# Gated cross-attention followed by shared and top-2 routed expert feed-forward

A Trainium2 kernel in raw Bass, and a series of changes to it. Each change is traced through the code, then its result is given.

The first Block loads weights and builds masks and selectors. The second runs a `Fori` over `B` on every engine: gated cross-attention, normalisation and the shared experts, with `un` and `base` stored to DRAM. A routing Block then ranks the experts per token and scatters each token's two copies into tiles of 512 rows; the next Block runs the `NT` tiles through their experts in two buffer slots, and the last gathers and sums. Engines are ordered by counted semaphores whose wait values are written in the loop variable, and `Steps` makes an engine wait for its own previous instruction.

## The inputs

The reference program's inputs, by name, type and shape:

~~~text
x: float32 [8, 512, 256]
ctx_1024: float32 [8, 512, 256]
L0_xattn_igate_w: float32 [8, 768]
L0_xattn_igate_b: float32 [8]
L0_xattn_fgate_w: float32 [8, 768]
L0_xattn_fgate_b: float32 [8]
L0_xattn_ln_scale: float32 [256]
L0_ffn_g_shared: float32 [256]
L0_ffn_W1_s: float32 [2, 256, 1024]
L0_ffn_b1_s: float32 [2, 1024]
L0_ffn_W2_s: float32 [2, 1024, 256]
L0_ffn_b2_s: float32 [2, 256]
L0_ffn_g_routed: float32 [256]
L0_ffn_W1_r: float32 [8, 256, 1024]
L0_ffn_b1_r: float32 [8, 1024]
L0_ffn_W2_r: float32 [8, 1024, 256]
L0_ffn_b2_r: float32 [8, 256]
L0_ffn_centroids: float32 [256, 8]
~~~

## The kernel

This version passes the check below. Parts that the changes do not touch are left out, as marked.

~~~python
import concourse.bass as bass
from concourse import mybir
from contextlib import ExitStack
fp32 = mybir.dt.float32
bf16 = mybir.dt.bfloat16
i32 = mybir.dt.int32
ALU = mybir.AluOpType
ACT = mybir.ActivationFunctionType
AX = mybir.AxisListType
P = 128
LN_EPS = 1e-5
RMS_EPS = 1.1920928955078125e-07
NORM_EPS = 1e-6
MASKED = -1.0e30
def xattn_moe_kernel(nc, x, ctxt, ig_w, ig_b, fg_w, fg_b, ln_scale, g_s, W1_s, b1_s, W2_s, b2_s,
                     g_r, W1_r, b1_r, W2_r, b2_r, centroids, out):
    B, S, D = x.shape
    NH = ig_w.shape[0]
    DH = D // NH
    J = S // P
    KD = D // P
    HG = NH // KD
    NS, _, HID = W1_s.shape
    NE = W1_r.shape[0]
    M = HID // P
    VW = DH + 1
    HW = HG * VW
    PW = 3 * VW
    VPAD = 2
    C = B * J
    T = 512
    TJ = T // P
    TOPK = 2
    NT = (B * S * TOPK + NE * (T - 1)) // T
    NL = B * S // T
    SCALE = float(DH) ** -0.5
    IG, FG, TR = 0, 32, 64
    xs_dram = nc.dram_tensor("sorted_tokens", [NT * T, D], fp32).ap()
    ys_dram = nc.dram_tensor("sorted_outputs", [NT * T, D], fp32).ap()
    un_dram = nc.dram_tensor("normed_tokens", [B * S, D], fp32).ap()
    base_dram = nc.dram_tensor("residual_and_shared", [B * S, D], fp32).ap()
# ... lines 42 to 51 left out
    with whole:
        def sb(stack, name, shape, dt=fp32):
            return stack.enter_context(nc.sbuf_tensor(name, shape, dt))
        def sem(name):
            return whole.enter_context(nc.semaphore(name))
        psum = [whole.enter_context(nc.psum_tensor(f"bank{i}", [P, 512], fp32)) for i in range(8)]
# ... lines 58 to 61 left out
        tile_expert = sb(whole, "tile_expert", [P, NT], i32)
        zeros = sb(whole, "zeros", [P, D])
        stage_a = ExitStack()
        A = lambda name, shape, dt=fp32: sb(stage_a, name, shape, dt)
# ... lines 66 to 81 left out
        eps = A("eps", [P, 2])
        exp_rhs = A("exp_rhs", [40, J, NH, P])
        exp_lhs = A("exp_lhs", [40, S])
        rows = A("rows", [72, S])
        frow = A("frow", [40, 5, S])
# ... lines 87 to 100 left out
        NPAIR = J * (J - 1) // 2
# ... lines 102 to 116 left out
        s_load = sem("s_load")
        s_const = sem("s_const")
        s_cpre = sem("s_cpre")
        s_gwT = sem("s_gwT")
        with nc.Block() as block:
            @block.sync
            def _(sp):
                sp.wait_ge(s_cpre, 1)
                loads = [
                    (gw_nat[IG:IG + NH, :], ig_w), (gw_nat[FG:FG + NH, :], fg_w),
                    (ig_bias[:, :], ig_b.rearrange("(h o) -> h o", o=1)),
                    (fg_bias[FG:FG + NH, :], fg_b.rearrange("(h o) -> h o", o=1)),
                    (lnsc[:, :], ln_scale.rearrange("(o d) -> o d", o=1).to_broadcast([P, D])),
                    (cent[:, :, :], centroids.rearrange("(k p) e -> p k e", p=P)),
                    (w1s[:, :, :, :], W1_s.rearrange("e (k p) h -> p e k h", p=P)),
                    (w2s[:, :, :, :], W2_s.rearrange("e (m p) d -> p e m d", p=P)),
                    (b2s2[:, :, :], b2_s.rearrange("(o e) d -> o e d", o=1).to_broadcast([P, NS, D])),
                ]
                with nc.allow_non_contiguous_dma(reason="small transposed vectors"):
                    for n, (dst, src) in enumerate(loads):
                        sp.dma_start(dst, src).then_inc(s_load, 16)
                    sp.dma_start(gs_col[:, :], g_s.rearrange("(k p) -> p k", p=P)).then_inc(s_load, 16)
                    for e in range(NS):
                        sp.dma_start(b1s[:, e, :], b1_s[e, :].rearrange("(m p) -> p m", p=P)).then_inc(s_load, 16)
                sp.wait_ge(s_load, 16 * (len(loads) + 1 + NS))
            @block.gpsimd
            def _(pool):
                nc.gpsimd.memset(ident[:, :], 0.0)
                nc.gpsimd.memset(negsel[:, :], 0.0)
                nc.gpsimd.memset(causal[:, :], 0.0)
                nc.gpsimd.memset(headmask[:, :], 1.0)
                nc.gpsimd.memset(exp_lhs[:, :], 0.0)
                nc.gpsimd.memset(rows[:, :], 0.0)
                nc.gpsimd.memset(blockmask[:, :, :], SCALE)
                nc.gpsimd.memset(exp_rhs[:, :, :, :], 0.0)
                nc.gpsimd.memset(vaug[:, :, :, :], 1.0)
                nc.gpsimd.memset(zrow[:, :], 0.0)
                nc.gpsimd.memset(eps[:, 0:1], LN_EPS)
                nc.gpsimd.memset(eps[:, 1:2], RMS_EPS).then_inc(s_const, 1)
                pool.wait_ge(s_const, 1)
                nc.gpsimd.affine_select(out=ident[:, :], in_=ident[:, :], compare_op=ALU.not_equal, fill=1.0,
                                        base=0, pattern=[[-1, P]], channel_multiplier=1)
                nc.gpsimd.affine_select(out=negsel[:, :], in_=negsel[:, :], compare_op=ALU.not_equal, fill=-1.0,
                                        base=0, pattern=[[-1, NH]], channel_multiplier=1)
                nc.gpsimd.affine_select(out=causal[:, :], in_=causal[:, :], compare_op=ALU.is_ge, fill=MASKED,
                                        base=0, pattern=[[1, P]], channel_multiplier=-1)
                nc.gpsimd.affine_select(out=headmask[:, :], in_=headmask[:, :], compare_op=ALU.is_ge, fill=0.0,
                                        base=0, pattern=[[-DH, HG]], channel_multiplier=1)
                nc.gpsimd.affine_select(out=blockmask[:, :, :], in_=blockmask[:, :, :], compare_op=ALU.is_ge,
                                        fill=0.0, base=0, pattern=[[-DH, HG], [0, VW]], channel_multiplier=1)
                nc.gpsimd.memset(exp_lhs[0:NH, :], 1.0).then_inc(s_const, 1)
                pool.wait_ge(s_const, 2)
                nc.gpsimd.affine_select(out=headmask[:, :], in_=headmask[:, :], compare_op=ALU.is_ge, fill=0.0,
                                        base=DH - 1, pattern=[[DH, HG]], channel_multiplier=-1)
                nc.gpsimd.affine_select(out=blockmask[:, :, :], in_=blockmask[:, :, :], compare_op=ALU.is_ge,
                                        fill=0.0, base=DH - 1, pattern=[[DH, HG], [0, VW]], channel_multiplier=-1)
                for j in range(J):
                    nc.gpsimd.affine_select(out=exp_rhs[:, j, :, :], in_=exp_rhs[:, j, :, :],
                                            compare_op=ALU.not_equal, fill=1.0, base=FG,
                                            pattern=[[1, NH], [0, P]], channel_multiplier=-1)
                nc.gpsimd.tensor_copy(identb[:, :], ident[:, :]).then_inc(s_const, 1)
            @block.vector
            def _(dve):
                nc.vector.memset(gw_nat, 0.0).then_inc(s_cpre, 1)
                nc.vector.memset(zeros[:, :], 0.0)
                dve.wait_ge(s_load, 16 * 12)
                nc.vector.tensor_tensor(b2s[:, :], b2s2[:, 0, :], b2s2[:, 1, :], ALU.add)
                dve.wait_ge(s_gwT, 1)
                pv = psum[0][:, 0:6 * 40].rearrange("p (n g) -> p n g", g=40)
                nc.vector.tensor_copy(gate_w[:, :, :], pv[:, 0:2 * KD, :]).then_inc(s_cpre, 1)
                dve.wait_ge(s_cpre, 2)
                nc.vector.tensor_tensor(gate_w[:, KD:2 * KD, :], gate_w[:, KD:2 * KD, :], pv[:, 2 * KD:3 * KD, :],
                                        ALU.add).then_inc(s_cpre, 1)
            @block.tensor
            def _(pe):
                pe.wait_ge(s_load, 16 * 12)
                pe.wait_ge(s_const, 3)
                for n in range(3 * KD):
                    last = nc.tensor.transpose(psum[0][:, n * 40:(n + 1) * 40], gw_nat[:, n * P:(n + 1) * P],
                                               ident[0:40, 0:40])
                last.then_inc(s_gwT, 1)
        s_x, s_c = sem("s_x"), sem("s_c")
        s_un_out, s_base_out = sem("s_un_out"), sem("s_base_out")
        xc_free = sem("xc_free")
        stats = sem("stats")
        rsq = sem("rsq")
        act = sem("act")
        chain = sem("chain")
        q_ready, tr_done, qcT_ready, qmask_ready = sem("q_ready"), sem("tr_done"), sem("qcT_ready"), sem("qmask_ready")
        gates_done, logsig_ready, rows_ready, lhs_ready = sem("gates_done"), sem("logsig_ready"), sem("rows_ready"), sem("lhs_ready")
        rhs_ready, cols_done, earg_ready, eexp_ready = sem("rhs_ready"), sem("cols_done"), sem("earg_ready"), sem("eexp_ready")
        vaug_ready, wv_ready, state_done, state_ready = sem("vaug_ready"), sem("wv_ready"), sem("state_done"), sem("state_ready")
        exp_done, score_done, decay_ready, ct_ready = sem("exp_done"), sem("score_done"), sem("decay_ready"), sem("ct_ready")
        inter_done, pv_done, hn_ready = sem("inter_done"), sem("pv_done"), sem("hn_ready")
        x1_ready, u_ready, un_ready = sem("x1_ready"), sem("u_ready"), sem("un_ready")
        unT_done, unT_ready, xs_ready, logit_done = sem("unT_done"), sem("unT_ready"), sem("xs_ready"), sem("logit_done")
        logit_read = sem("logit_read")
        up_done, gelu_done, down_done, base_ready = sem("up_done"), sem("gelu_done"), sem("down_done"), sem("base_ready")
        def wait_apart(engine, semaphore, value):
            value = engine.snap(value)
            engine.wait_ge(s_const, 3)
            engine.wait_ge(semaphore, value)
        class Steps:
            def __init__(self, engine, semaphore, i, n):
                self.engine, self.semaphore, self.first, self.n, self.k = engine, semaphore, i * n, n, 0
            def done(self, instruction, alone=False):
                self.k += 1
                instruction.then_inc(self.semaphore, 1)
                (wait_apart if alone else type(self.engine).wait_ge)(self.engine, self.semaphore, self.first + self.k)
            def end(self):
                assert self.k == self.n, self.k
        with nc.Block() as block:
            @block.sync
            def _(sp):
                with sp.Fori(0, B) as b:
                    wait_apart(sp, xc_free, b + 1)
                    sp.dma_start(xb[:, :, :], x_v[bass.ds(b, 1)].rearrange("b p j d -> (b p) j d")).then_inc(s_x, 16)
                    sp.dma_start(cb[:, :, :], c_v[bass.ds(b, 1)].rearrange("b p j d -> (b p) j d")).then_inc(s_c, 16)
                    wait_apart(sp, un_ready, b + 1)
                    sp.dma_start(un_v[bass.ds(b, 1)].rearrange("b p j d -> (b p) j d"), un[:, :, :]).then_inc(s_un_out, 16)
                    wait_apart(sp, base_ready, b + 1)
                    sp.dma_start(base_v[bass.ds(b, 1)].rearrange("b p j d -> (b p) j d"), base[:, :, :]).then_inc(s_base_out, 16)
                    sp.wait_ge(s_un_out, 16 * b + 16)
                    wait_apart(sp, s_base_out, 16 * b + 16)
            @block.gpsimd
            def _(pool):
                with pool.Fori(0, B) as b:
                    pool.wait_ge(s_c, 16 * b + 16)
                    wait_apart(pool, xc_free, b + 1)
                    nc.gpsimd.tensor_copy(vaug[:, :, 0:NH, 0:DH], cb[:, :, :].rearrange("p j (h e) -> p j h e", e=DH)
                                          ).then_inc(vaug_ready, 1)
                    wait_apart(pool, qcT_ready, J * b + J)
                    for g in range(KD):
                        for r in range(HG):
                            last = nc.gpsimd.tensor_scalar(qmask[:, g, r, :], qcT[:, g, :], headmask[:, r:r + 1], None,
                                                           ALU.mult)
                    last.then_inc(qmask_ready, 1)
                    pool.wait_ge(rows_ready, b + 1)
                    for j in range(J):
                        last = nc.gpsimd.tensor_tensor(
                            exp_rhs[0:NH, j, :, :], negsel[:, :].unsqueeze(2).to_broadcast([NH, NH, P]),
                            rows[0:NH, j * P:(j + 1) * P].unsqueeze(1).to_broadcast([NH, NH, P]), ALU.mult)
                    last.then_inc(rhs_ready, 1)
                    pool.wait_ge(eexp_ready, b + 1)
                    n = 0
                    for j in range(J - 1):
                        for i in range(j + 1):
                            w = eexp[:, (i * (J - 1) + j) * NH:(i * (J - 1) + j + 1) * NH]
                            last = nc.gpsimd.tensor_tensor(wv[:, n, :, :], vaug[:, i, 0:NH, :],
                                                           w.unsqueeze(2).to_broadcast([P, NH, VW]), ALU.mult)
                            n += 1
                    last.then_inc(wv_ready, 1)
            @block.scalar
            def _(sc):
                with sc.Fori(0, B) as b:
                    own = Steps(sc, act, b, 12)
                    def rsqrt(k, src, col, scale):
                        sc.wait_ge(stats, 3 * b + k + 1)
                        own.done(nc.scalar.activation(nw[:, 1, :], src, ACT.Ln, bias=eps[:, col:col + 1], scale=scale))
                        nc.scalar.activation(nw[:, 0, :], nw[:, 1, :], ACT.Exp, scale=-0.5).then_inc(rsq, 1)
                    rsqrt(0, mv[:, :, 1], 0, 1.0)
                    for j in range(J):
                        sc.wait_ge(tr_done, J * b + j + 1)
                        nc.scalar.copy(qcT[:, :, j * P:(j + 1) * P],
                                       psum[2 + j][:, :].rearrange("p (k s) -> p k s", s=P)).then_inc(qcT_ready, 1)
                    sc.wait_ge(gates_done, b + 1)
                    own.done(nc.scalar.activation(frow[FG:FG + NH, 0, :], psum[6][FG:FG + NH, :], ACT.Abs,
                                                  bias=fg_bias[FG:FG + NH, :]))
                    own.done(nc.scalar.activation(frow[FG:FG + NH, 1, :], frow[FG:FG + NH, 0, :], ACT.Exp, scale=-1.0))
                    nc.scalar.activation(frow[FG:FG + NH, 2, :], frow[FG:FG + NH, 1, :], ACT.Ln, bias=1.0
                                         ).then_inc(logsig_ready, 1)
                    sc.wait_ge(rows_ready, b + 1)
                    nc.scalar.copy(exp_lhs[FG:FG + NH, :], rows[FG:FG + NH, :]).then_inc(lhs_ready, 1)
                    sc.wait_ge(earg_ready, b + 1)
                    nc.scalar.activation(eexp[:, :], earg[:, :], ACT.Exp).then_inc(eexp_ready, 1)
# ... lines 292 to 319 left out
                            nc.scalar.activation(hT[:, e % 2, m, :], psum[n % 2][:, :], ACT.Gelu,
                                                 bias=b1s[:, e, m:m + 1]).then_inc(gelu_done, 1)
                    own.end()
            @block.vector
            def _(dve):
                nc.vector.memset(junk[:, 0:1], 0.0).then_inc(xc_free, 1)
                with dve.Fori(0, B) as b:
                    own = Steps(dve, chain, b, 39)
                    ts, tt, stt = nc.vector.tensor_scalar, nc.vector.tensor_tensor, nc.vector.scalar_tensor_tensor
                    def moments(src, k):
                        for j in range(J):
                            last = nc.vector.bn_stats(bn6[:, j, :], src[:, j, :])
                        own.done(last, alone=True)
                        for j in range(J):
                            last = nc.vector.bn_aggr(mv[:, j, :], bn6[:, j, :])
                        last.then_inc(stats, 1)
                        dve.wait_ge(stats, 3 * b + k + 1)
                    def refine(k, v, e, scale):
                        own.done(ts(nw[:, 2, :], v, scale, e, ALU.mult, ALU.add))
                        dve.wait_ge(rsq, 4 * b + k + 1)
                        own.done(tt(nw[:, 3, :], nw[:, 0, :], nw[:, 0, :], ALU.mult))
                        own.done(stt(nw[:, 2, :], nw[:, 3, :], -0.5, nw[:, 2, :], ALU.mult, ALU.mult))
                        own.done(stt(nw[:, 3, :], nw[:, 2, :], 1.5, nw[:, 0, :], ALU.add, ALU.mult))
                    def normed(dst, src):
                        for j in range(J):
                            last = ts(dst[:, j, :], src[:, j, :], mv[:, j, 0:1], nw[:, 3, j:j + 1],
                                      ALU.subtract, ALU.mult)
                        return last
# ... lines 348 to 352 left out
                    dve.wait_ge(logsig_ready, b + 1)
                    own.done(ts(frow[FG:FG + NH, 3, :], psum[6][FG:FG + NH, :], fg_bias[FG:FG + NH, :], 0.0,
                                ALU.add, ALU.min))
                    own.done(tt(frow[FG:FG + NH, 4, :], frow[FG:FG + NH, 3, :], frow[FG:FG + NH, 2, :], ALU.subtract))
                    own.done(nc.vector.tensor_tensor_scan(cs[:, :], zrow[FG:FG + NH, :], frow[FG:FG + NH, 4, :], 0.0,
                                                          ALU.add, ALU.add))
                    own.done(stt(rows[FG:FG + NH, :], psum[6][IG:IG + NH, :], ig_bias[:, :], cs[:, :],
                                 ALU.add, ALU.subtract))
                    own.done(nc.vector.tensor_tensor_scan(rows[0:NH, :], rows[FG:FG + NH, :], rows[FG:FG + NH, :],
                                                          -3.0e38, ALU.max, ALU.max))
                    tt(rows[TR:TR + NH, :], cs[:, :], rows[0:NH, :], ALU.add).then_inc(rows_ready, 1)
# ... lines 364 to 367 left out
                    NW = (J - 1) * (J - 1) * NH
                    for i in range(J - 1):
                        ev = earg[:, i * (J - 1) * NH:(i + 1) * (J - 1) * NH].rearrange("p (j h) -> p j h", h=NH)
                        last = tt(ev, nm, cv[:, i:i + 1, FG:FG + NH].to_broadcast([P, J - 1, NH]), ALU.add)
                    rv = earg[:, NW:NW + (J - 1) * NH].rearrange("p (j h) -> p j h", h=NH)
                    stt(rv, cv[:, 1:J, 0:NH], -1.0, nm, ALU.mult, ALU.subtract)
# ... lines 374 to 383 left out
                    for j in range(J):
# ... lines 385 to 396 left out
                        for g in range(KD):
                            pvv = psum[5 + g][:, 0:HG * PW].rearrange("p (h e) -> p h e", e=PW)[:, :, 0:VW]
                            dst = hn[:, j, g * HG:(g + 1) * HG, :]
                            if j > 0:
                                last = tt(dst, dst, pvv, ALU.add)
                            else:
                                last = nc.vector.tensor_copy(dst, pvv)
                        last.then_inc(hn_ready, 1)
# ... lines 405 to 415 left out
                    own.done(tt(qn[:, :, :], qn[:, :, :], lnsc[:, :].unsqueeze(1).to_broadcast([P, J, D]), ALU.mult))
                    tt(x1[:, :, :], qn[:, :, :], xb[:, :, :], ALU.add).then_inc(x1_ready, 1)
                    dve.wait_ge(x1_ready, b + 1)
                    nc.vector.memset(junk[:, 0:1], 0.0).then_inc(xc_free, 1)
                    moments(x1, 2)
                    refine(2, mv[:, :, 1], LN_EPS, 1.0)
# ... lines 422 to 426 left out
                    for j in range(J):
                        last = ts(un[:, j, :], hh[:, j, :], nw[:, 3, j:j + 1], None, ALU.mult)
                    last.then_inc(un_ready, 1)
                    own.done(nc.vector.reciprocal(nw[:, 2, :], nw[:, 3, :]))
                    own.done(tt(base[:, :, :], base[:, :, :], b2s[:, :].unsqueeze(1).to_broadcast([P, J, D]), ALU.add))
# ... lines 432 to 439 left out
                    for h in range(2):
                        last = tt(base[:, 2 * h:2 * h + 2, :], base[:, 2 * h:2 * h + 2, :],
                                  psum[6 + h][:, :].rearrange("p (j d) -> p j d", d=D), ALU.add)
                    last.then_inc(base_ready, 1)
                    dve.wait_ge(s_base_out, 16 * b + 16)
                    dve.wait_ge(s_un_out, 16 * b + 16)
                    own.end()
            @block.tensor
            def _(pe):
                with pe.Fori(0, B) as b:
                    mm, tr = nc.tensor.matmul, nc.tensor.transpose
                    pe.wait_ge(q_ready, b + 1)
                    pe.wait_ge(s_c, 16 * b + 16)
                    for j in range(J):
# ... lines 454 to 457 left out
                        last.then_inc(tr_done, 1)
                    pe.wait_ge(qcT_ready, J * b + J)
                    for k in range(2 * KD):
                        last = mm(psum[6][0:40, :], gate_w[:, k, :], qcT[:, k, :], start=k == 0, stop=k == 2 * KD - 1)
# ... lines 462 to 465 left out
                    pe.wait_ge(rhs_ready, b + 1)
                    mm(psum[7][:, J * 72:J * 72 + (J - 1) * NH], exp_lhs[0:NH, 0:P], exp_rhs[0:NH, 0:J - 1, :, P - 1],
                       start=True, stop=True).then_inc(cols_done, 1)
                    pe.wait_ge(wv_ready, b + 1)
                    for g in range(KD):
# ... lines 471 to 479 left out
                    for j in range(J):
# ... lines 481 to 503 left out
                        last.then_inc(pv_done, 1)
                    pe.wait_ge(un_ready, b + 1)
                    for k in range(KD):
                        for j in range(J):
# ... lines 508 to 532 left out
                    last.then_inc(down_done, 1)
                    pe.wait_ge(base_ready, b + 1)
                    pe.wait_ge(logit_read, b + 1)
        stage_a.close()
        stage_r = ExitStack()
        R = lambda name, shape, dt=fp32: sb(stage_r, name, shape, dt)
# ... lines 539 to 552 left out
        count = R("count", [P, NE])
        first = R("first", [P, NE])
        ntile = R("ntile", [P, NE])
        ends = R("ends", [P, NE])
# ... lines 557 to 564 left out
        NX = 4
# ... lines 566 to 575 left out
        ROWS_FILL = NT * T // P
        with nc.Block() as block:
            @block.sync
            def _(sp):
                sp.dma_start(xs_dram.rearrange("(p n) d -> p n d", p=P),
                             zeros[:, :].unsqueeze(1).to_broadcast([P, ROWS_FILL, D])).then_inc(s_fill, 16)
                for c in range(C):
                    if c >= NX:
                        sp.wait_ge(s_scat[c % NX], 32 * (c // NX))
                    sp.dma_start(xrow[:, c % NX, :], un_c[c]).then_inc(s_row[c % NX], 16)
            @block.gpsimd
            def _(pool):
                nc.gpsimd.memset(ones[:, :], 1.0)
                nc.gpsimd.memset(tri[:, :], 1.0)
                nc.gpsimd.memset(zc[:, :], 0.0)
                nc.gpsimd.memset(earlier[:, :, :], 1.0)
                nc.gpsimd.iota(limits[:, :], pattern=[[T, NL]], base=0, channel_multiplier=0,
                               allow_small_or_imprecise_dtypes=True)
                nc.gpsimd.iota(numbers[:, :], pattern=[[1, NT]], base=0, channel_multiplier=0,
                               allow_small_or_imprecise_dtypes=True).then_inc(r_const, 1)
                pool.wait_ge(r_const, 1)
                nc.gpsimd.affine_select(out=tri[:, :], in_=tri[:, :], compare_op=ALU.is_gt, fill=0.0, base=0,
                                        pattern=[[1, P]], channel_multiplier=-1)
                nc.gpsimd.affine_select(out=earlier[:, :, :], in_=earlier[:, :, :], compare_op=ALU.is_gt, fill=0.0,
                                        base=0, pattern=[[1, NE], [-1, NE]], channel_multiplier=0).then_inc(r_const, 1)
                pool.wait_ge(r_slots, 1)
                pool.wait_ge(s_fill, 16)
                for c in range(C):
                    pool.wait_ge(s_row[c % NX], 16 * (c // NX + 1))
                    for k in range(TOPK):
                        nc.gpsimd.indirect_dma_start(
                            out=xs_dram, out_offset=bass.IndirectOffsetOnAxis(ap=slots[:, k, c:c + 1], axis=0),
                            in_=xrow[:, c % NX, :], in_offset=None).then_inc(s_scat[c % NX], 16)
                for i in range(NX):
                    pool.wait_ge(s_scat[i], 32 * (C // NX))
            @block.scalar
            def _(sc):
                nc.scalar.activation(tmp[:, :, :], logits[:, :, :], ACT.Exp, scale=-1.0).then_inc(r_exp, 1)
            @block.tensor
            def _(pe):
                pe.wait_ge(r_const, 2)
                pe.wait_ge(r_sel, 1)
                nc.tensor.matmul(psum[0][:, 0:NE * C], tri[:, :], sel[:, :, :].rearrange("p e c -> p (e c)"),
                                 start=True, stop=True)
                nc.tensor.matmul(psum[1][:, 0:NE * C], ones[:, :], sel[:, :, :].rearrange("p e c -> p (e c)"),
                                 start=True, stop=True).then_inc(r_cnt, 1)
            @block.vector
            def _(dve):
                own = Steps(dve, r_chain, 0, 37)
                ts, tt, stt = nc.vector.tensor_scalar, nc.vector.tensor_tensor, nc.vector.scalar_tensor_tensor
                dve.wait_ge(r_exp, 1)
                own.done(ts(tmp[:, :, :], tmp[:, :, :], 1.0, None, ALU.add))
                own.done(nc.vector.reciprocal(prob[:, :, :], tmp[:, :, :]))
                dve.wait_ge(r_const, 2)
                pf = prob[:, :, :].unsqueeze(2).to_broadcast([P, C, NE, NE])
                pe_ = prob[:, :, :].unsqueeze(3).to_broadcast([P, C, NE, NE])
                ca = cmp_a[:, :, :].rearrange("p (c e) f -> p c e f", e=NE)
                cbv = cmp_b[:, :, :].rearrange("p (c e) f -> p c e f", e=NE)
                own.done(tt(ca, pf, pe_, ALU.is_gt))
                own.done(tt(cbv, pf, pe_, ALU.is_equal))
                own.done(tt(cbv, cbv, earlier[:, :, :].unsqueeze(1).to_broadcast([P, C, NE, NE]), ALU.mult))
                own.done(tt(cmp_a[:, :, :], cmp_a[:, :, :], cmp_b[:, :, :], ALU.add))
                own.done(nc.vector.tensor_reduce(rank[:, :, :].rearrange("p c e -> p (c e)"), cmp_a[:, :, :], AX.X, ALU.add))
                for k in range(TOPK):
                    own.done(ts(pick[:, k, :, :], rank[:, :, :], float(k), None, ALU.is_equal))
                tt(sel[:, :, :].rearrange("p e c -> p c e"), pick[:, 0, :, :], pick[:, 1, :, :], ALU.add).then_inc(r_sel, 1)
                own.done(nc.vector.tensor_reduce(tmp2[:, :], prob[:, :, :], AX.X, ALU.add))
                own.done(nc.vector.reciprocal(tmp2[:, :], tmp2[:, :]))
                for k in range(TOPK):
                    own.done(tt(tmp[:, :, :], pick[:, k, :, :], prob[:, :, :], ALU.mult))
                    own.done(nc.vector.tensor_reduce(gates[:, k, :], tmp[:, :, :], AX.X, ALU.add))
                    own.done(tt(gates[:, k, :], gates[:, k, :], tmp2[:, :], ALU.mult))
                dve.wait_ge(r_cnt, 1)
                own.done(nc.vector.tensor_copy(total[:, :], psum[1][:, 0:NE * C]))
                own.done(nc.vector.tensor_tensor_scan(upto[:, :], zc[:, :], total[:, :], 0.0, ALU.add, ALU.add))
                own.done(tt(total[:, :], upto[:, :], total[:, :], ALU.subtract))
                own.done(tt(pos[:, :, :].rearrange("p e c -> p (e c)"), total[:, :], psum[0][:, 0:NE * C], ALU.add))
                tv = total[:, :].rearrange("p (e c) -> p e c", c=C)
                uv = upto[:, :].rearrange("p (e c) -> p e c", c=C)
                own.done(nc.vector.tensor_copy(first[:, :], tv[:, :, 0]))
                own.done(tt(count[:, :], uv[:, :, C - 1], first[:, :], ALU.subtract))
                own.done(tt(over[:, :, :], count[:, :].unsqueeze(2).to_broadcast([P, NE, NL]),
                            limits[:, :].unsqueeze(1).to_broadcast([P, NE, NL]), ALU.is_gt))
                own.done(nc.vector.tensor_reduce(ntile[:, :], over[:, :, :], AX.X, ALU.add))
                own.done(nc.vector.tensor_tensor_scan(ends[:, :], zc[:, 0:NE], ntile[:, :], 0.0, ALU.add, ALU.add))
                own.done(tt(delta[:, :], ends[:, :], ntile[:, :], ALU.subtract))
                own.done(stt(delta[:, :], delta[:, :], float(T), first[:, :], ALU.mult, ALU.subtract))
                own.done(tt(pos[:, :, :], pos[:, :, :], delta[:, :].unsqueeze(2).to_broadcast([P, NE, C]), ALU.add))
                for k in range(TOPK):
                    own.done(tt(tmp[:, :, :], pick[:, k, :, :], pos[:, :, :].rearrange("p e c -> p c e"), ALU.mult))
                    own.done(nc.vector.tensor_reduce(slotf[:, k, :], tmp[:, :, :], AX.X, ALU.add))
                own.done(tt(owner[:, :, :], numbers[:, :].unsqueeze(2).to_broadcast([P, NT, NE]),
                            ends[:, :].unsqueeze(1).to_broadcast([P, NT, NE]), ALU.is_ge))
                own.done(nc.vector.tensor_reduce(ownerf[:, :], owner[:, :, :], AX.X, ALU.add))
                own.done(ts(ownerf[:, :], ownerf[:, :], float(NE - 1), None, ALU.min))
                own.done(nc.vector.tensor_copy(tile_expert[:, :], ownerf[:, :]))
                nc.vector.tensor_copy(slots[:, :, :], slotf[:, :, :]).then_inc(r_slots, 1)
                own.end()
# ... lines 674 to 677 left out
        w1 = [Cc(f"w1_{i}", [P, KD, HID]) for i in range(2)]
        w2 = [Cc(f"w2_{i}", [P, M, D]) for i in range(2)]
        b1 = [Cc(f"b1_{i}", [P, M]) for i in range(2)]
        b2 = [Cc(f"b2_{i}", [P, D]) for i in range(2)]
        xt = [Cc(f"xt_{i}", [P, TJ, D]) for i in range(2)]
        xT = [Cc(f"xT_{i}", [P, KD, T]) for i in range(2)]
        hid = [Cc(f"hid_{i}", [P, M, T]) for i in range(2)]
        yt = [Cc(f"yt_{i}", [P, TJ, D]) for i in range(2)]
        s_gr = sem("s_gr")
        t_load = [[sem(f"t_load{i}_{n}") for n in range(5)] for i in range(2)]
        t_tr, t_xT, t_up, t_gelu, t_down, t_y = (sem(n) for n in ("t_tr", "t_xT", "t_up", "t_gelu", "t_down", "t_y"))
        t_out = [sem(f"t_out{i}") for i in range(2)]
        w1_v = W1_r.rearrange("e (k p) h -> e p k h", p=P)
        w2_v = W2_r.rearrange("e (m p) d -> e p m d", p=P)
        b1_v = b1_r.rearrange("e (m p) -> e p m", p=P)
        PAIRS = NT // 2
        def tiles(engine, body):
            for i in range(2):
                body(i, i, 0)
            with engine.Fori(1, PAIRS) as r:
                for i in range(2):
                    body(2 * r + i, i, r)
            if NT % 2:
                body(NT - 1, 0, PAIRS)
        with nc.Block() as block:
            @block.sync
            def _(sp):
                with nc.allow_non_contiguous_dma(reason="a column per half"):
                    sp.dma_start(gr_col[:, :], g_r.rearrange("(k p) -> p k", p=P)).then_inc(s_gr, 16)
                def body(n, i, half):
                    e = sp.value_load(tile_expert[0:1, bass.ds(n, 1)], min_val=0, max_val=NE - 1)
                    if not (isinstance(half, int) and half == 0):
                        wait_apart(sp, t_y, n - 1)
                    sp.dma_start(xt[i][:, :, :], xs_v[bass.ds(n, 1)].rearrange("n p j d -> (n p) j d")).then_inc(t_load[i][0], 16)
                    sp.dma_start(w1[i][:, :, :], w1_v[bass.ds(e, 1)].rearrange("e p k h -> (e p) k h")).then_inc(t_load[i][1], 16)
                    with nc.allow_non_contiguous_dma(reason="a bias column per hidden chunk"):
                        sp.dma_start(b1[i][:, :], b1_v[bass.ds(e, 1)].rearrange("e p m -> (e p) m")).then_inc(t_load[i][2], 16)
                    sp.dma_start(w2[i][:, :, :], w2_v[bass.ds(e, 1)].rearrange("e p m d -> (e p) m d")).then_inc(t_load[i][3], 16)
                    sp.dma_start(b2[i][:, :], b2_r[bass.ds(e, 1), :].to_broadcast([P, D])).then_inc(t_load[i][4], 16)
                tiles(sp, body)
            @block.tensor
            def _(pe):
                def body(n, i, half):
                    pe.wait_ge(t_load[i][0], 16 * half + 16)
                    for k in range(KD):
                        for j in range(TJ):
                            last = nc.tensor.transpose(psum[4 + k][:, j * P:(j + 1) * P], xt[i][:, j, k * P:(k + 1) * P],
                                                       ident[:, :])
                    last.then_inc(t_tr, 1)
                    pe.wait_ge(t_xT, n + 1)
                    pe.wait_ge(t_load[i][1], 16 * half + 16)
                    for m in range(M):
                        if m >= 2:
                            pe.wait_ge(t_gelu, M * n + m - 1)
                        for k in range(KD):
                            last = nc.tensor.matmul(psum[m % 2][:, :], w1[i][:, k, m * P:(m + 1) * P], xT[i][:, k, :],
                                                    start=k == 0, stop=k == KD - 1)
                        last.then_inc(t_up, 1)
                    pe.wait_ge(t_load[i][3], 16 * half + 16)
                    pe.wait_ge(t_gelu, M * n + M)
                    for j in range(TJ):
                        for m in range(M):
                            last = nc.tensor.matmul(psum[6 + j // 2][:, (j % 2) * D:(j % 2 + 1) * D],
                                                    hid[i][:, m, j * P:(j + 1) * P], w2[i][:, m, :],
                                                    start=m == 0, stop=m == M - 1)
                    last.then_inc(t_down, 1)
                    pe.wait_ge(t_y, n + 1)
                tiles(pe, body)
            @block.scalar
            def _(sc):
                def body(n, i, half):
                    sc.wait_ge(t_load[i][2], 16 * half + 16)
                    for m in range(M):
                        sc.wait_ge(t_up, M * n + m + 1)
                        nc.scalar.activation(hid[i][:, m, :], psum[m % 2][:, :], ACT.Gelu, bias=b1[i][:, m:m + 1]
                                             ).then_inc(t_gelu, 1)
                    sc.wait_ge(t_y, n + 1)
                    sc.dma_start(ys_v[bass.ds(n, 1)].rearrange("n p j d -> (n p) j d"), yt[i][:, :, :]).then_inc(t_out[i], 16)
                tiles(sc, body)
                sc.wait_ge(t_out[0], 16 * (NT - PAIRS))
                sc.wait_ge(t_out[1], 16 * PAIRS)
            @block.vector
            def _(dve):
                dve.wait_ge(s_gr, 16)
                def body(n, i, half):
                    dve.wait_ge(t_tr, n + 1)
                    for k in range(KD):
                        last = nc.vector.tensor_scalar(xT[i][:, k, :], psum[4 + k][:, :], gr_col[:, k:k + 1], None, ALU.mult)
                    last.then_inc(t_xT, 1)
                    dve.wait_ge(t_down, n + 1)
                    dve.wait_ge(t_load[i][4], 16 * half + 16)
                    if not (isinstance(half, int) and half == 0):
                        dve.wait_ge(t_out[i], 16 * half)
                    for h in range(2):
                        last = nc.vector.tensor_tensor(
                            yt[i][:, 2 * h:2 * h + 2, :], psum[6 + h][:, :].rearrange("p (j d) -> p j d", d=D),
                            b2[i][:, :].unsqueeze(1).to_broadcast([P, 2, D]), ALU.add)
                    last.then_inc(t_y, 1)
                tiles(dve, body)
        stage_c.close()
        stage_d = ExitStack()
        NB = 4
        bs = sb(stage_d, "bs", [P, NB, D])
        ya = sb(stage_d, "ya", [P, TOPK, NB, D])
        yo = sb(stage_d, "yo", [P, NB, D])
        d_base = [sem(f"d_base{i}") for i in range(NB)]
        d_y = [sem(f"d_y{i}") for i in range(NB)]
        d_sum, d_res = sem("d_sum"), sem("d_res")
        d_out = [sem(f"d_out{i}") for i in range(NB)]
        with nc.Block() as block:
            @block.sync
            def _(sp):
                for c in range(C):
                    if c >= NB:
                        sp.wait_ge(d_res, c - NB + 1)
                    sp.dma_start(bs[:, c % NB, :], base_c[c]).then_inc(d_base[c % NB], 16)
            @block.gpsimd
            def _(pool):
                for c in range(C):
                    if c >= NB:
                        pool.wait_ge(d_res, c - NB + 1)
                    for k in range(TOPK):
                        nc.gpsimd.indirect_dma_start(
                            out=ya[:, k, c % NB, :], out_offset=None, in_=ys_dram,
                            in_offset=bass.IndirectOffsetOnAxis(ap=slots[:, k, c:c + 1], axis=0)).then_inc(d_y[c % NB], 16)
            @block.vector
            def _(dve):
                for c in range(C):
                    i = c % NB
                    dve.wait_ge(d_base[i], 16 * (c // NB + 1))
                    dve.wait_ge(d_y[i], 32 * (c // NB + 1))
                    nc.vector.scalar_tensor_tensor(bs[:, i, :], ya[:, 0, i, :], gates[:, 0, c:c + 1], bs[:, i, :],
                                                   ALU.mult, ALU.add).then_inc(d_sum, 1)
                    dve.wait_ge(d_sum, c + 1)
                    if c >= NB:
                        dve.wait_ge(d_out[i], 16 * (c // NB))
                    nc.vector.scalar_tensor_tensor(yo[:, i, :], ya[:, 1, i, :], gates[:, 1, c:c + 1], bs[:, i, :],
                                                   ALU.mult, ALU.add).then_inc(d_res, 1)
            @block.scalar
            def _(sc):
                for c in range(C):
                    sc.wait_ge(d_res, c + 1)
                    sc.dma_start(out_c[c], yo[:, c % NB, :]).then_inc(d_out[c % NB], 16)
                for i in range(NB):
                    sc.wait_ge(d_out[i], 16 * (C // NB))
        stage_d.close()
_INS = ['x', 'ctx_1024', 'L0_xattn_igate_w', 'L0_xattn_igate_b', 'L0_xattn_fgate_w', 'L0_xattn_fgate_b',
        'L0_xattn_ln_scale', 'L0_ffn_g_shared', 'L0_ffn_W1_s', 'L0_ffn_b1_s', 'L0_ffn_W2_s', 'L0_ffn_b2_s',
        'L0_ffn_g_routed', 'L0_ffn_W1_r', 'L0_ffn_b1_r', 'L0_ffn_W2_r', 'L0_ffn_b2_r', 'L0_ffn_centroids']
def kernel(**inputs):
    import numpy as _np
    import concourse.bacc as _bacc
    from concourse import mybir as _mybir
    from concourse.bass_utils import run_bass_kernel_spmd as _run
    nc = _bacc.Bacc("TRN2", target_bir_lowering=False, num_devices=1)
    arrays, args = {}, []
    for name in _INS:
        a = _np.ascontiguousarray(inputs[name])
        arrays[f"in_{name}_dram"] = a
        args.append(nc.dram_tensor(f"in_{name}_dram", a.shape, _mybir.dt.from_np(a.dtype), kind="ExternalInput").ap())
    o = nc.dram_tensor("out_0_dram", inputs['x'].shape, _mybir.dt.float32, kind="ExternalOutput").ap()
# ... lines 839 to 842 left out
~~~

## The check

Each version is built for the chip and then run in the instruction-level simulator with its race detector on. The run must end, and the outputs must be finite and agree with the reference within bounds. A version can fail by a data race (a PSUM bank conflict among them), a semaphore race, a deadlock, NaN or inf, wrong values, a read of memory that it has not written, or a refusal by the build. The simulator fills memory that was never written with NaN and refuses most reads of bytes that still belong to an earlier tile.

## Change 1, to the kernel above

~~~diff
--- before.py
+++ after.py
@@ -212,10 +212,10 @@
         unT_done, unT_ready, xs_ready, logit_done = sem("unT_done"), sem("unT_ready"), sem("xs_ready"), sem("logit_done")
         logit_read = sem("logit_read")
         up_done, gelu_done, down_done, base_ready = sem("up_done"), sem("gelu_done"), sem("down_done"), sem("base_ready")
+        passed = sem("passed")
         def wait_apart(engine, semaphore, value):
-            value = engine.snap(value)
-            engine.wait_ge(s_const, 3)
             engine.wait_ge(semaphore, value)
+            engine.sem_inc(passed, 1)
         class Steps:
             def __init__(self, engine, semaphore, i, n):
                 self.engine, self.semaphore, self.first, self.n, self.k = engine, semaphore, i * n, n, 0
~~~

In `wait_apart`, the `snap` of the value and the wait on `s_const` are removed, and the engine now increments a new semaphore, `passed`, after its wait. Two things are to be checked: whether `passed` may be incremented by several engines with no order among them, and whether each wait in `wait_apart` uses the current iteration's value without `snap`.

`wait_apart` is called by sync, by gpsimd and, through `alone=True` in `moments`, by vector. Each call adds 1 to `passed`. The name first exists in this diff, and no line of the diff waits on it, so no engine's progress depends on the order or the sum of these additions.

The values are `b + 1`, `J * b + J`, `16 * b + 16`, `n - 1` and `self.first + self.k`, which is 39 times `b` plus `k`. Each is an expression in the loop variable, or a constant in the odd last tile, and the kernel above already waits on such values without `snap`, as in `sp.wait_ge(s_un_out, 16 * b + 16)` and in the plain branch of `Steps.done`. In trip `b`, `xc_free` must reach `b + 1`: one memset before the loop plus one in each earlier trip.

The dropped wait on `s_const` leaves the constants ordered. The tensor engine runs `pe.wait_ge(s_const, 3)` before the transposes that raise `s_gwT`; vector runs `dve.wait_ge(s_gwT, 1)` before it first raises `xc_free`; sync and gpsimd both wait on `xc_free`.

Verdict: it passes the check.

Result: the version passed the check.

## Change 2, to the kernel above

~~~diff
--- before.py
+++ after.py
@@ -212,40 +212,45 @@
         unT_done, unT_ready, xs_ready, logit_done = sem("unT_done"), sem("unT_ready"), sem("xs_ready"), sem("logit_done")
         logit_read = sem("logit_read")
         up_done, gelu_done, down_done, base_ready = sem("up_done"), sem("gelu_done"), sem("down_done"), sem("base_ready")
-        def wait_apart(engine, semaphore, value):
-            value = engine.snap(value)
+        def apart(engine):
             engine.wait_ge(s_const, 3)
-            engine.wait_ge(semaphore, value)
         class Steps:
             def __init__(self, engine, semaphore, i, n):
                 self.engine, self.semaphore, self.first, self.n, self.k = engine, semaphore, i * n, n, 0
             def done(self, instruction, alone=False):
                 self.k += 1
                 instruction.then_inc(self.semaphore, 1)
-                (wait_apart if alone else type(self.engine).wait_ge)(self.engine, self.semaphore, self.first + self.k)
+                if alone:
+                    apart(self.engine)
+                self.engine.wait_ge(self.semaphore, self.first + self.k)
             def end(self):
                 assert self.k == self.n, self.k
         with nc.Block() as block:
             @block.sync
             def _(sp):
                 with sp.Fori(0, B) as b:
-                    wait_apart(sp, xc_free, b + 1)
+                    apart(sp)
+                    sp.wait_ge(xc_free, b + 1)
                     sp.dma_start(xb[:, :, :], x_v[bass.ds(b, 1)].rearrange("b p j d -> (b p) j d")).then_inc(s_x, 16)
                     sp.dma_start(cb[:, :, :], c_v[bass.ds(b, 1)].rearrange("b p j d -> (b p) j d")).then_inc(s_c, 16)
-                    wait_apart(sp, un_ready, b + 1)
+                    apart(sp)
+                    sp.wait_ge(un_ready, b + 1)
                     sp.dma_start(un_v[bass.ds(b, 1)].rearrange("b p j d -> (b p) j d"), un[:, :, :]).then_inc(s_un_out, 16)
-                    wait_apart(sp, base_ready, b + 1)
+                    apart(sp)
+                    sp.wait_ge(base_ready, b + 1)
                     sp.dma_start(base_v[bass.ds(b, 1)].rearrange("b p j d -> (b p) j d"), base[:, :, :]).then_inc(s_base_out, 16)
                     sp.wait_ge(s_un_out, 16 * b + 16)
-                    wait_apart(sp, s_base_out, 16 * b + 16)
+                    sp.wait_ge(s_base_out, 16 * b + 16)
             @block.gpsimd
             def _(pool):
                 with pool.Fori(0, B) as b:
+                    apart(pool)
                     pool.wait_ge(s_c, 16 * b + 16)
-                    wait_apart(pool, xc_free, b + 1)
+                    pool.wait_ge(x1_ready, b)
                     nc.gpsimd.tensor_copy(vaug[:, :, 0:NH, 0:DH], cb[:, :, :].rearrange("p j (h e) -> p j h e", e=DH)
                                           ).then_inc(vaug_ready, 1)
-                    wait_apart(pool, qcT_ready, J * b + J)
+                    apart(pool)
+                    pool.wait_ge(qcT_ready, J * b + J)
                     for g in range(KD):
                         for r in range(HG):
                             last = nc.gpsimd.tensor_scalar(qmask[:, g, r, :], qcT[:, g, :], headmask[:, r:r + 1], None,
@@ -687,14 +692,13 @@
         t_load = [[sem(f"t_load{i}_{n}") for n in range(5)] for i in range(2)]
         t_tr, t_xT, t_up, t_gelu, t_down, t_y = (sem(n) for n in ("t_tr", "t_xT", "t_up", "t_gelu", "t_down", "t_y"))
         t_out = [sem(f"t_out{i}") for i in range(2)]
+        freed = [sem(f"freed{i}") for i in range(2)]
         w1_v = W1_r.rearrange("e (k p) h -> e p k h", p=P)
         w2_v = W2_r.rearrange("e (m p) d -> e p m d", p=P)
         b1_v = b1_r.rearrange("e (m p) -> e p m", p=P)
         PAIRS = NT // 2
         def tiles(engine, body):
-            for i in range(2):
-                body(i, i, 0)
-            with engine.Fori(1, PAIRS) as r:
+            with engine.Fori(0, PAIRS) as r:
                 for i in range(2):
                     body(2 * r + i, i, r)
             if NT % 2:
@@ -706,8 +710,8 @@
                     sp.dma_start(gr_col[:, :], g_r.rearrange("(k p) -> p k", p=P)).then_inc(s_gr, 16)
                 def body(n, i, half):
                     e = sp.value_load(tile_expert[0:1, bass.ds(n, 1)], min_val=0, max_val=NE - 1)
-                    if not (isinstance(half, int) and half == 0):
-                        wait_apart(sp, t_y, n - 1)
+                    apart(sp)
+                    sp.wait_ge(freed[i], half + 1)
                     sp.dma_start(xt[i][:, :, :], xs_v[bass.ds(n, 1)].rearrange("n p j d -> (n p) j d")).then_inc(t_load[i][0], 16)
                     sp.dma_start(w1[i][:, :, :], w1_v[bass.ds(e, 1)].rearrange("e p k h -> (e p) k h")).then_inc(t_load[i][1], 16)
                     with nc.allow_non_contiguous_dma(reason="a bias column per hidden chunk"):
@@ -758,6 +762,8 @@
                 sc.wait_ge(t_out[1], 16 * PAIRS)
             @block.vector
             def _(dve):
+                nc.vector.memset(zeros[:, 0:1], 0.0).then_inc(freed[0], 1)
+                nc.vector.memset(zeros[:, 0:1], 0.0).then_inc(freed[1], 1)
                 dve.wait_ge(s_gr, 16)
                 def body(n, i, half):
                     dve.wait_ge(t_tr, n + 1)
@@ -766,13 +772,13 @@
                     last.then_inc(t_xT, 1)
                     dve.wait_ge(t_down, n + 1)
                     dve.wait_ge(t_load[i][4], 16 * half + 16)
-                    if not (isinstance(half, int) and half == 0):
-                        dve.wait_ge(t_out[i], 16 * half)
+                    dve.wait_ge(t_out[i], 16 * half)
                     for h in range(2):
                         last = nc.vector.tensor_tensor(
                             yt[i][:, 2 * h:2 * h + 2, :], psum[6 + h][:, :].rearrange("p (j d) -> p j d", d=D),
                             b2[i][:, :].unsqueeze(1).to_broadcast([P, 2, D]), ALU.add)
                     last.then_inc(t_y, 1)
+                    nc.vector.memset(zeros[:, 0:1], 0.0).then_inc(freed[i], 1)
                 tiles(dve, body)
         stage_c.close()
         stage_d = ExitStack()
~~~

`wait_apart` is replaced by a separate `apart`, gpsimd waits on `x1_ready` instead of `xc_free`, `tiles` loops from 0 without peeled bodies, and `freed` semaphores gate the slot loads. Two things are to be checked: whether `freed[i]` rises only after all reads of slot `i` are finished, and whether the waits on `freed[i]` and `t_out[i]` are right from `r` equal to 0.

The tensor engine reads `xt[i]`, `w1[i]` and `w2[i]`, scalar reads `b1[i]`, and vector reads `b2[i]`. The memset that raises `freed[i]` in `body` follows `dve.wait_ge(t_down, n + 1)`, and `t_down` follows `pe.wait_ge(t_gelu, M * n + M)`. It also stands behind the reads of `b2[i]` on vector's strict FIFO queue. `freed[i]` therefore rises after every read of the slot.

At `r` equal to 0, sync needs 1 on `freed[i]`, supplied ahead of the loop, and `t_out[i]` needs 0. At `r` the counts are `1 + r` and `16 * r`, which match the waits.

Those first increments come from two memsets, one directly behind the other, both writing `zeros[:, 0:1]`. Completion of the first raises `freed[0]`, on which sync alone waits. Vector waits on nothing between them; `dve.wait_ge(s_gr, 16)` comes after both. The second write of the same bytes is thus unordered against the first, a data race. Both store 0.0 and this Block never reads `zeros`, so the stored bytes are the same in either order.

Verdict: it fails with a data race.

Result: the version failed with a data race.

~~~text
RaceCondition: Single-core race (core 0)
WRITE(zeros) without proper synchronization with prior op WRITE(zeros) which is DVE instruction #894, but this WRITE is only synchronized with DVE instructions through #893.
Prior Instruction I-1936 : DVE Memset out=[dt.float32@zeros_set:[[256, 128], [1, 1]]] mode=Const constant=0  update:S[freed0]++1
Current Instruction I-1937 : DVE Memset out=[dt.float32@zeros_set:[[256, 128], [1, 1]]] mode=Const constant=0  update:S[freed1]++1
~~~

## Change 3, to the kernel above

~~~diff
--- before.py
+++ after.py
@@ -212,40 +212,45 @@
         unT_done, unT_ready, xs_ready, logit_done = sem("unT_done"), sem("unT_ready"), sem("xs_ready"), sem("logit_done")
         logit_read = sem("logit_read")
         up_done, gelu_done, down_done, base_ready = sem("up_done"), sem("gelu_done"), sem("down_done"), sem("base_ready")
-        def wait_apart(engine, semaphore, value):
-            value = engine.snap(value)
+        def apart(engine):
             engine.wait_ge(s_const, 3)
-            engine.wait_ge(semaphore, value)
         class Steps:
             def __init__(self, engine, semaphore, i, n):
                 self.engine, self.semaphore, self.first, self.n, self.k = engine, semaphore, i * n, n, 0
             def done(self, instruction, alone=False):
                 self.k += 1
                 instruction.then_inc(self.semaphore, 1)
-                (wait_apart if alone else type(self.engine).wait_ge)(self.engine, self.semaphore, self.first + self.k)
+                if alone:
+                    apart(self.engine)
+                self.engine.wait_ge(self.semaphore, self.first + self.k)
             def end(self):
                 assert self.k == self.n, self.k
         with nc.Block() as block:
             @block.sync
             def _(sp):
                 with sp.Fori(0, B) as b:
-                    wait_apart(sp, xc_free, b + 1)
+                    apart(sp)
+                    sp.wait_ge(xc_free, b + 1)
                     sp.dma_start(xb[:, :, :], x_v[bass.ds(b, 1)].rearrange("b p j d -> (b p) j d")).then_inc(s_x, 16)
                     sp.dma_start(cb[:, :, :], c_v[bass.ds(b, 1)].rearrange("b p j d -> (b p) j d")).then_inc(s_c, 16)
-                    wait_apart(sp, un_ready, b + 1)
+                    apart(sp)
+                    sp.wait_ge(un_ready, b + 1)
                     sp.dma_start(un_v[bass.ds(b, 1)].rearrange("b p j d -> (b p) j d"), un[:, :, :]).then_inc(s_un_out, 16)
-                    wait_apart(sp, base_ready, b + 1)
+                    apart(sp)
+                    sp.wait_ge(base_ready, b + 1)
                     sp.dma_start(base_v[bass.ds(b, 1)].rearrange("b p j d -> (b p) j d"), base[:, :, :]).then_inc(s_base_out, 16)
                     sp.wait_ge(s_un_out, 16 * b + 16)
-                    wait_apart(sp, s_base_out, 16 * b + 16)
+                    sp.wait_ge(s_base_out, 16 * b + 16)
             @block.gpsimd
             def _(pool):
                 with pool.Fori(0, B) as b:
+                    apart(pool)
                     pool.wait_ge(s_c, 16 * b + 16)
-                    wait_apart(pool, xc_free, b + 1)
+                    pool.wait_ge(x1_ready, b)
                     nc.gpsimd.tensor_copy(vaug[:, :, 0:NH, 0:DH], cb[:, :, :].rearrange("p j (h e) -> p j h e", e=DH)
                                           ).then_inc(vaug_ready, 1)
-                    wait_apart(pool, qcT_ready, J * b + J)
+                    apart(pool)
+                    pool.wait_ge(qcT_ready, J * b + J)
                     for g in range(KD):
                         for r in range(HG):
                             last = nc.gpsimd.tensor_scalar(qmask[:, g, r, :], qcT[:, g, :], headmask[:, r:r + 1], None,
@@ -687,6 +692,7 @@
         t_load = [[sem(f"t_load{i}_{n}") for n in range(5)] for i in range(2)]
         t_tr, t_xT, t_up, t_gelu, t_down, t_y = (sem(n) for n in ("t_tr", "t_xT", "t_up", "t_gelu", "t_down", "t_y"))
         t_out = [sem(f"t_out{i}") for i in range(2)]
+        freed = [sem(f"freed{i}") for i in range(2)]
         w1_v = W1_r.rearrange("e (k p) h -> e p k h", p=P)
         w2_v = W2_r.rearrange("e (m p) d -> e p m d", p=P)
         b1_v = b1_r.rearrange("e (m p) -> e p m", p=P)
@@ -706,8 +712,8 @@
                     sp.dma_start(gr_col[:, :], g_r.rearrange("(k p) -> p k", p=P)).then_inc(s_gr, 16)
                 def body(n, i, half):
                     e = sp.value_load(tile_expert[0:1, bass.ds(n, 1)], min_val=0, max_val=NE - 1)
-                    if not (isinstance(half, int) and half == 0):
-                        wait_apart(sp, t_y, n - 1)
+                    apart(sp)
+                    sp.wait_ge(freed[i], half + 1)
                     sp.dma_start(xt[i][:, :, :], xs_v[bass.ds(n, 1)].rearrange("n p j d -> (n p) j d")).then_inc(t_load[i][0], 16)
                     sp.dma_start(w1[i][:, :, :], w1_v[bass.ds(e, 1)].rearrange("e p k h -> (e p) k h")).then_inc(t_load[i][1], 16)
                     with nc.allow_non_contiguous_dma(reason="a bias column per hidden chunk"):
@@ -758,6 +764,8 @@
                 sc.wait_ge(t_out[1], 16 * PAIRS)
             @block.vector
             def _(dve):
+                nc.vector.memset(zeros[:, 0:1], 0.0).then_inc(freed[0], 1)
+                nc.vector.memset(zeros[:, 0:1], 0.0).then_inc(freed[1], 1)
                 dve.wait_ge(s_gr, 16)
                 def body(n, i, half):
                     dve.wait_ge(t_tr, n + 1)
@@ -766,13 +774,13 @@
                     last.then_inc(t_xT, 1)
                     dve.wait_ge(t_down, n + 1)
                     dve.wait_ge(t_load[i][4], 16 * half + 16)
-                    if not (isinstance(half, int) and half == 0):
-                        dve.wait_ge(t_out[i], 16 * half)
+                    dve.wait_ge(t_out[i], 16 * half)
                     for h in range(2):
                         last = nc.vector.tensor_tensor(
                             yt[i][:, 2 * h:2 * h + 2, :], psum[6 + h][:, :].rearrange("p (j d) -> p j d", d=D),
                             b2[i][:, :].unsqueeze(1).to_broadcast([P, 2, D]), ALU.add)
                     last.then_inc(t_y, 1)
+                    nc.vector.memset(zeros[:, 0:1], 0.0).then_inc(freed[i], 1)
                 tiles(dve, body)
         stage_c.close()
         stage_d = ExitStack()
~~~

`wait_apart` is replaced by a separate `apart`, gpsimd waits on `x1_ready` instead of `xc_free`, and `freed` semaphores gate the slot loads, while `tiles` keeps its peeled bodies. Two things are to be checked: whether the `freed[i]` and `t_out[i]` waits are valid in the peeled bodies and continue correctly in `Fori`, and whether `freed[i]` rises only after all reads of slot `i`.

In the peeled bodies `half` is 0: sync waits for 1 on `freed[i]`, which the memsets ahead of `tiles` supply, and `t_out[i]` must reach 0. `Fori` starts at `r` equal to 1. Slot `i` gets its initial increment and one from its peeled body, so the wait for `r + 1` is 2 against 2, and `16 * r` is 16 against one store. Both sides then grow by one body per trip.

The memset in `body` is issued behind the `tensor_tensor` that reads `b2[i]`, on a strict FIFO engine, after the wait on `t_down`. That wait lies behind the tensor engine's reads of the slot and scalar's reads of `b1[i]`, so `freed[i]` does not rise early.

The two initial memsets decide. Each writes column 0 of `zeros` on all partitions, and vector issues the second with no wait after the first; `freed[0]` is waited for by sync only. Nothing establishes that the first write is complete, so two writes to the same bytes race. Since both write 0.0 and nothing here reads `zeros`, only the detector's rule is broken, not a chip's result.

Verdict: it fails with a data race.

Result: the version failed with a data race.

~~~text
RaceCondition: Single-core race (core 0)
WRITE(zeros) without proper synchronization with prior op WRITE(zeros) which is DVE instruction #894, but this WRITE is only synchronized with DVE instructions through #893.
Prior Instruction I-2166 : DVE Memset out=[dt.float32@zeros_set:[[256, 128], [1, 1]]] mode=Const constant=0  update:S[freed0]++1
Current Instruction I-2167 : DVE Memset out=[dt.float32@zeros_set:[[256, 128], [1, 1]]] mode=Const constant=0  update:S[freed1]++1
~~~
